# A change to a kernel

A Trainium2 kernel in raw Bass for eight cores. Each change is traced through the code before it is run; then its result is given, and at the end why.

## The inputs

From the reference program:

~~~python
kernel_name = 'mk_sandwich_d1_jaxref_1024_8fa582'
~~~

The reference program's inputs, by name, type and shape, before any split over the cores:

~~~text
L0_attn_x: float32 [8, 4096, 1024]
L0_ffn_slot_init: float32 [64, 1024]
L0_ffn_w1: float32 [2048, 512]
L0_ffn_b1: float32 [512]
L0_ffn_w2: float32 [512, 64]
L0_ffn_b2: float32 [64]
L0_ffn_tau: float32 [1]
L0_ffn_Wih: float32 [3072, 1024]
L0_ffn_Whh: float32 [3072, 1024]
L0_ffn_bih: float32 [3072]
L0_ffn_bhh: float32 [3072]
L0_ffn_wq: float32 [1024, 256]
L0_ffn_bq: float32 [256]
L0_ffn_wk: float32 [1024, 256]
L0_ffn_bk: float32 [256]
L0_ffn_wv: float32 [1024, 1024]
L0_ffn_bv: float32 [1024]
L0_ffn_ln_g: float32 [1024]
L0_ffn_ln_b: float32 [1024]
L0_ffn_wvp: float32 [1024, 1024]
L0_ffn_bvp: float32 [1024]
L0_ffn_wo: float32 [1024, 1024]
L0_ffn_bo: float32 [1024]
~~~

## The kernel

This version passes the check below.

~~~python
import numpy as np
import ml_dtypes
import concourse.bass as bass
import concourse.mybir as mybir
from concourse.bass_utils import run_bass_kernel_spmd
from contextlib import ExitStack
F32 = mybir.dt.float32
BF16 = mybir.dt.bfloat16
AF = mybir.ActivationFunctionType
OP = mybir.AluOpType
AX = mybir.AxisListType.X
P = 128
NT = 32
NP = NT // 2
D = 1024
H = 512
NS = 64
DQ = 256
EPS = 1e-5
NCORES = 8
NX1 = 5
NX3 = 8
GC = 4
NW = 2
NMID = 4
NSL = NW + NMID
NCHUNK = 52
NG = NCHUNK // GC
ROWS = ("bhr", "bhz", "bhn", "bir", "biz", "bin", "bv", "bvp", "g", "b", "bo")
NROW = 2 * len(ROWS)
SELECT = {"r": ("bhr", "bir"), "z": ("bhz", "biz"), "hn": ("bhn",), "in": ("bin",), "bv": ("bv",),
          "bvp": ("bvp",), "g": ("g",), "b": ("b",), "bo0": 0, "bo1": 1}
NSEL = len(SELECT)
BY_TILE = ("stats", "make_x1", "cumsum", "sq_c", "scale2", "make_x2", "sq_x", "make_x3", "trans",
           "evac_t", "slot_in")
ORDER = [
    ("hidden_b", -2), ("top", -3), ("sq_x", -1), ("stats", 6), ("sq_c", 1), ("shift", -3),
    ("make_x2", 0), ("trans", -2), ("hidden_a", -2), ("exps", -3), ("weigh", -3), ("scale2", 1),
    ("sq_x", 0), ("cumsum", 2), ("make_x3", -1), ("slot_in", -8), ("slot_in", -7), ("make_x1", 3),
    ("make_x2", 1), ("gelu_b", -2), ("evac_t", -2), ("make_x3", 0), ("gelu_a", -2), ("stats", 7),
    ("sq_c", 2), ("scale2", 2), ("trans", -1), ("logits", -2), ("cumsum", 3), ("evac_t", -1),
    ("make_x1", 4),
]
class Lane:
    def __init__(self, sem):
        self.sem = sem
        self.count = 0
        self.ops = []
        self.reached = {}
    def _need(self, need):
        out = []
        for tok in need:
            if tok is None:
                continue
            sem, val = tok
            if self.reached.get(id(sem), 0) < val:
                self.reached[id(sem)] = val
                out.append(tok)
        return out
    def put(self, fn, *need):
        w = self._need(need)
        self.count += 1
        self.ops.append((w, fn, self.sem, 1))
        return (self.sem, self.count)
    def quiet(self, fn, *need):
        self.ops.append((self._need(need), fn, None, 0))
    def dma(self, sem, fn, *need):
        self.ops.append((self._need(need), fn, sem, 16))
        return (sem, 16)
    def wait(self, *need):
        self.ops.append((self._need(need), None, None, 0))
    def play(self, eng):
        for waits, fn, sem, inc in self.ops:
            for s, v in waits:
                eng.wait_ge(s, v)
            if fn is None:
                continue
            ins = fn(eng)
            if sem is not None:
                ins.then_inc(sem, inc)
def _build():
    nc = bass.Bass("TRN2", target_bir_lowering=False)
    def din(name, shp, dt=F32):
        return nc.dram_tensor(name, shp, dt, kind="ExternalInput").ap()
    x_d = din("x", [NT * P, D])
    out_d = nc.dram_tensor("out", [NT * P, D], F32, kind="ExternalOutput").ap()
    w1a_d = din("w1a", [P, 8 * H])
    w1b_d = din("w1b", [P, 8 * H])
    w2_d = din("w2", [P, 4 * NS])
    b1_d = din("b1", [H])
    b2_d = din("b2", [NS])
    tau_d = din("tau", [1])
    st_d = din("slotT", [P, 8 * NS])
    spk_d = din("slotP", [P, H])
    whh_d = din("whh", [3, P, 8 * D])
    wmid_d = din("wmid", [NG, P, GC * D])
    rows_d = din("rows", [NROW, H])
    bqk_d = din("bqk", [P, 4])
    wbf_d = nc.dram_tensor("wbf", [NG, P, GC * D], BF16, kind="Internal").ap()
    cmat_d = din("c_mat", [P, 4 * P], BF16)
    ce2_d = din("c_e2", [P, NT])
    cps_d = din("c_ps", [P, P])
    csel_d = din("c_sel", [NS, NSEL * P], BF16)
    x_r = x_d.rearrange("(j p) c -> p j c", p=P)
    out_r = out_d.rearrange("(j p) c -> p j c", p=P)
    def row(ap, n, parts):
        return ap.rearrange("(o j) -> o j", o=1).broadcast_to((parts, n))
    es = ExitStack()
    with es:
        sbt = lambda name, shp, dt=F32: es.enter_context(nc.sbuf_tensor(name, shp, dt))
        nsem = [0]
        def sem(name):
            nsem[0] += 1
            return es.enter_context(nc.semaphore(f"{name}_{nsem[0]}"))
        PE, DV, AC, PO = (Lane(sem(n)) for n in ("pe", "dv", "ac", "po"))
        SP = Lane(None)
        sb_x = sbt("sb_x", [P, NT * D])
        cmat = sbt("cmat", [P, 4 * P], BF16)
        c_e2 = sbt("ce2", [P, NT])
        alpha = sbt("alpha", [P, NT * NS], BF16)
        gh = sbt("gh", [P, 3 * H])
        sT = sbt("sT", [P, 8 * NS], BF16)
        w2 = sbt("w2_s", [P, 4 * NS], BF16)
        b2b = sbt("b2b", [P, NS])
        mv = sbt("mv", [P, NT * 2])
        nm = sbt("nm", [P, NT])
        r1 = sbt("r1", [P, NT])
        sq = sbt("sqs", [P, NT])
        s2 = sq
        vr = sbt("vr", [P, NT])
        r3 = vr
        half = sbt("half", [P, 4])
        tmp = sbt("tmp", [P, 8])
        smT = sbt("smT", [P, 8], BF16)
        smf = sbt("smf", [P, 8])
        crow = sbt("crow", [P, H], BF16)
        brow = sbt("brow", [NS, H], BF16)
        csel = sbt("csel", [NS, NSEL * P], BF16)
        tau = sbt("tau_s", [P, 1])
        itau = sbt("itau", [P, 1])
        bn6 = sbt("bn6", [P, 24])
        wsl = sbt("wsl", [P, NW * GC * D], BF16)
        tri, upr, one, eye = (cmat[:, k * P:(k + 1) * P] for k in range(4))
        R0 = es.enter_context(nc.psum_tensor("R0", [P, D], F32))
        R1 = es.enter_context(nc.psum_tensor("R1", [P, D], F32))
        R2 = es.enter_context(nc.psum_tensor("R2", [P, D], F32))
        R3 = es.enter_context(nc.psum_tensor("R3", [P, D], F32))
        RR = [R0, R1, R2, R3]
        SI = R2[:, 0:H]
        XB = R2[:, H:D].bitcast(BF16)
        BA = R3[:, 0:H]
        BB = R3[:, H:D]
        ea = ExitStack()
        sba = lambda name, shp, dt=F32: ea.enter_context(nc.sbuf_tensor(name, shp, dt))
        x1b = sba("x1b", [P, NX1 * D], BF16)
        w1a = sba("w1a_s", [P, 8 * H], BF16)
        junk = sba("junk", [P, D], BF16)
        xT = sba("xT", [P, 8 * 2 * P], BF16)
        htb = sba("htb", [P, 4 * 2 * P], BF16)
        x3b = sba("x3b_s", [P, NX3 * D], BF16)
        Lb = sba("Lb", [P, 2 * 4 * NS])
        db = sba("db", [P, 4 * NS])
        eb = db
        m8 = sba("m8", [P, 2 * 32])
        zb = sba("zb", [P, 4])
        rz = sba("rz", [P, 4])
        w1b = x3b[:, 4 * D:4 * D + 8 * H]
        rowf = x3b[0:NS, 3 * D:4 * D].bitcast(F32)
        b1r = Lb[0:NS, 0:H]
        xtail = sb_x[:, 24 * D:32 * D].bitcast(BF16)
        whh_at = (xtail[:, 0:8 * D], xtail[:, 8 * D:16 * D], wsl[:])
        def xs(j):
            return sb_x[:, j * D:(j + 1) * D]
        def x1s(j):
            return x1b[:, (j % NX1) * D:(j % NX1 + 1) * D]
        def x3s(j):
            return x3b[:, (j % NX3) * D:(j % NX3 + 1) * D]
        xTv = xT[:].rearrange("p (c t k) -> p c t k", t=2, k=P)
        kc = SP.dma(sem("c"), lambda s: s.dma_start(out=cmat[:], in_=cmat_d))
        xin = {}
        def load_x(a, n, *need):
            k = SP.dma(sem("x"), lambda s: s.dma_start(
                out=sb_x[:, a * D:(a + n) * D].rearrange("p (j c) -> p j c", c=D),
                in_=x_r[:, a:a + n, :]), *need)
            for j in range(a, a + n):
                xin[j] = k
        def gdma(name, out, in_, *need):
            return PO.dma(sem(name), lambda g: g.dma_start(out=out, in_=in_), *need)
        kst = gdma("st", sT[:], st_d)
        krz0 = PO.put(lambda g: g.memset(rowf, 0.0))
        khalf = PO.put(lambda g: g.memset(half[:], -0.5))
        kcz = PO.put(lambda g: g.memset(crow[:], 0.0))
        kbz = PO.put(lambda g: g.memset(brow[:], 0.0))
        load_x(0, 2)
        ke2 = SP.dma(sem("e2"), lambda s: s.dma_start(out=c_e2[:], in_=ce2_d))
        ktau = SP.dma(sem("tau"), lambda s: s.dma_start(out=tau[:], in_=row(tau_d, 1, P)))
        kb1 = SP.dma(sem("b1"), lambda s: s.dma_start(out=b1r, in_=row(b1_d, H, NS)))
        kb2 = SP.dma(sem("b2"), lambda s: s.dma_start(out=b2b[:], in_=row(b2_d, NS, P)))
        load_x(2, 2)
        krow = [SP.dma(sem("rows"), lambda s, o=o: s.dma_start(out=rowf[o:o + NROW, :], in_=rows_d), krz0)
                for o in (0, 32)]
        ksel = SP.dma(sem("sel"), lambda s: s.dma_start(out=csel[:], in_=csel_d))
        for a in range(4, 24, 2):
            load_x(a, 2)
        kw1a = gdma("w1a", w1a[:], w1a_d, xin[0])
        kw1b = gdma("w1b", w1b, w1b_d)
        kw2 = gdma("w2", w2[:], w2_d)
        kwh = {}
        t = DV.put(lambda v: v.tensor_reduce(smf[:], sT[:].rearrange("p (c s) -> p c s", s=NS),
                                             axis=AX, op=OP.add), kst)
        ksm = DV.put(lambda v: v.tensor_scalar(smT[:], smf[:], 1.0 / NS, None, op0=OP.mult), t)
        kst1, kr1, kx1, kC, kq, ks2, kx2, kv, kr3, kx3 = ({} for _ in range(10))
        kT, kxT, khA, khB, kgA, kgB, kL, kLe, kmx, kd, ke, kal, ksi, kag = ({} for _ in range(14))
        tt = {}
        def stats(j):
            b = bn6[:, (j % 2) * 12:(j % 2) * 12 + 12]
            DV.put(lambda v: v.bn_stats(b[:, 0:6], sb_x[:, j * D:j * D + H]), xin[j])
            t = DV.put(lambda v: v.bn_stats(b[:, 6:12], sb_x[:, j * D + H:(j + 1) * D]))
            kag[j] = DV.put(lambda v: v.bn_aggr(mv[:, 2 * j:2 * j + 2], b), t)
            n = 2 if j in (1, 3) else 4 if j > 3 and j % 4 == 3 else 0
            if not n:
                return
            a = j - n + 1
            mvp = mv[:, 2 * a:2 * j + 2].rearrange("p (t k) -> p t k", k=2)
            kn = DV.put(lambda v: v.tensor_scalar(nm[:, a:j + 1], mvp[:, :, 0], -1.0, None, op0=OP.mult), kag[j])
            t = PO.put(lambda g: g.tensor_scalar(r1[:, a:j + 1], mvp[:, :, 1], EPS, 1.0,
                                                 op0=OP.add, op1=OP.mult), kag[j])
            kr = PO.put(lambda g: g.tensor_tensor(r1[:, a:j + 1], r1[:, a:j + 1], half[:, 0:n],
                                                  op=OP.pow), t, khalf)
            for q in range(a, j + 1):
                kst1[q], kr1[q] = kn, kr
        def make_x1(j):
            kx1[j] = PO.put(lambda g: g.tensor_scalar(x1s(j), xs(j), nm[:, j:j + 1], r1[:, j:j + 1],
                                                      op0=OP.add, op1=OP.mult),
                            kr1[j], kst1[j], kC.get(j - NX1 + 2))
        def cumsum(j):
            R = RR[j % 2]
            first = j < 2
            if j >= 2:
                for h in range(2):
                    PE.quiet(lambda e, h=h: e.matmul(R[:, h * H:(h + 1) * H], upr, x1s(j - 2)[:, h * H:(h + 1) * H],
                                                     start=False, stop=False, skip_group_check=True),
                             kx1[j - 2], kx2[j - 2], kq[j - 2])
            if j >= 1:
                for h in range(2):
                    PE.quiet(lambda e, h=h: e.matmul(R[:, h * H:(h + 1) * H], one, x1s(j - 1)[:, h * H:(h + 1) * H],
                                                     start=(j == 1), stop=False, skip_group_check=True),
                             kx1[j - 1], kc)
            PE.quiet(lambda e: e.matmul(R[:, 0:H], tri, x1s(j)[:, 0:H], start=(j == 0), stop=True,
                                        skip_group_check=True), kx1[j], kc)
            kC[j] = PE.put(lambda e: e.matmul(R[:, H:D], tri, x1s(j)[:, H:D], start=(j == 0), stop=True,
                                              skip_group_check=True))
        def sq_c(j):
            kq[j] = AC.put(lambda a: a.activation(junk[:], RR[j % 2][:], AF.Square, scale=1.0 / 32.0,
                                                  accum_out=sq[:, j:j + 1]), kC[j], tt.get("junk"))
            tt["junk"] = kq[j]
        def scale2(j):
            t = PO.put(lambda g: g.tensor_tensor(s2[:, j:j + 1], sq[:, j:j + 1], c_e2[:, j:j + 1], op=OP.add),
                       kq[j], ke2)
            ks2[j] = PO.put(lambda g: g.tensor_tensor(s2[:, j:j + 1], s2[:, j:j + 1], half[:, 0:1], op=OP.pow), t)
        def make_x2(j):
            kx2[j] = DV.put(lambda v: v.scalar_tensor_tensor(xs(j), RR[j % 2][:], s2[:, j:j + 1], xs(j),
                                                             op0=OP.mult, op1=OP.add), ks2[j], kx1[j])
        def sq_x(j):
            kv[j] = AC.put(lambda a: a.activation(junk[:], xs(j), AF.Square, bias=nm[:, j:j + 1],
                                                  accum_out=vr[:, j:j + 1]), kx2[j], tt.get("junk"))
            tt["junk"] = kv[j]
        def make_x3(j):
            t = PO.put(lambda g: g.tensor_scalar(r3[:, j:j + 1], vr[:, j:j + 1], 1.0 / D, EPS,
                                                 op0=OP.mult, op1=OP.add), kv[j])
            t = PO.put(lambda g: g.tensor_tensor(r3[:, j:j + 1], r3[:, j:j + 1], half[:, 0:1], op=OP.pow), t)
            kx3[j] = PO.put(lambda g: g.tensor_scalar(x3s(j), xs(j), nm[:, j:j + 1], r3[:, j:j + 1],
                                                      op0=OP.add, op1=OP.mult),
                            t, kx2[j], ksi.get(j - NX3), kT.get(j - NX3), kc0 if 4 <= j < NX3 else None,
                            *(kbr if j == 3 else ()))
        def trans(j):
            for dc in range(8):
                fn = lambda e, dc=dc: e.transpose(XB[:, dc * P:(dc + 1) * P],
                                                  x3s(j)[:, dc * P:(dc + 1) * P], eye)
                if dc < 7:
                    PE.quiet(fn, kx3[j], kxT.get(j - 1))
                else:
                    kT[j] = PE.put(fn)
        def evac_t(j):
            kxT[j] = DV.put(lambda v: v.tensor_copy(xTv[:, :, j % 2, :],
                                                    XB.rearrange("p (c k) -> p c k", k=P)),
                            kT[j], khA.get(j // 2 - 1), khB.get(j // 2 - 1))
        def hidden(i, bank, jcs, out, *need):
            for q, jc in enumerate(jcs):
                ob = bank[:, q * 2 * P:(q + 1) * 2 * P]
                for dc in range(8):
                    PE.quiet(lambda e, jc=jc, dc=dc, ob=ob, q=q: e.matmul(
                        ob, w1a[:, dc * H + jc * P:dc * H + (jc + 1) * P],
                        xT[:, dc * 2 * P:(dc + 1) * 2 * P], start=(q == 0 and dc == 0), stop=False,
                        skip_group_check=True), kxT[2 * i], kxT[2 * i + 1], kw1a, *need)
                out[i] = PE.put(lambda e, jc=jc, ob=ob: e.matmul(
                    ob, crow[:, jc * P:(jc + 1) * P], one.unsqueeze(1).broadcast_to((P, 2, P)),
                    start=False, stop=True, skip_group_check=True), *kcr)
        def hidden_a(i):
            hidden(i, BA, (0, 1), khA, kLe.get(i - 1))
        def hidden_b(i):
            hidden(i, BB, (2, 3), khB, kgB.get(i - 1), tt.get("ghB"))
        def gelu_a(i):
            kgA[i] = AC.put(lambda a: a.activation(htb[:, 0:H], BA, AF.Gelu), khA[i], kL.get(i - 1))
        def gelu_b(i):
            kgB[i] = AC.put(lambda a: a.activation(htb[:, H:D], BB, AF.Gelu), khB[i], kL.get(i - 1))
        def logits(i):
            for t2 in range(2):
                for jc in range(4):
                    fn = lambda e, t2=t2, jc=jc: e.matmul(
                        BA[:, t2 * NS:(t2 + 1) * NS], htb[:, jc * 2 * P + t2 * P:jc * 2 * P + (t2 + 1) * P],
                        w2[:, jc * NS:(jc + 1) * NS], start=(t2 == 0 and jc == 0), stop=(jc == 3),
                        skip_group_check=True)
                    if t2 == 1 and jc == 3:
                        kL[i] = PE.put(fn)
                    else:
                        PE.quiet(fn, kgA[i], kgB[i], kw2)
        def Lg(k):
            return Lb[:, (k % 2) * 4 * NS:(k % 2 + 1) * 4 * NS]
        def m8g(k, r):
            v = m8[:, (k % 2) * 32:(k % 2 + 1) * 32].rearrange("p (t k) -> p t k", k=8)
            return v[:, :, r:r + 1].broadcast_to((P, 4, NS))
        def by4(ap):
            return ap.rearrange("p (t s) -> p t s", s=NS)
        def top(i):
            k, o = i // 2, (i % 2) * 2 * NS
            lo = Lg(k)[:, o:o + 2 * NS]
            kLe[i] = DV.put(lambda v: v.tensor_tensor(
                lo.rearrange("p (t s) -> p t s", s=NS), BA[:, 0:2 * NS].rearrange("p (t s) -> p t s", s=NS),
                b2b[:].unsqueeze(1).broadcast_to((P, 2, NS)), op=OP.add), kL[i], kb2, kal.get(4 * k - 5))
            for t2 in range(2):
                q = (k % 2) * 32 + (i % 2) * 16 + 8 * t2
                kmx[i] = DV.put(lambda v, t2=t2, q=q: v.max(out=m8[:, q:q + 8], in_=lo[:, t2 * NS:(t2 + 1) * NS]),
                                kLe[i])
        def shift(i):
            if i % 2:
                k = i // 2
                kd[k] = DV.put(lambda v: v.tensor_tensor(by4(db[:]), by4(Lg(k)), m8g(k, 0), op=OP.subtract),
                               kmx[i], ke.get(k - 1))
        def exps(i):
            if i % 2:
                k = i // 2
                AC.quiet(lambda a: a.preload_act_table(AF.Exp))
                ke[k] = AC.put(lambda a: a.activation(eb[:], db[:], AF.Exp, scale=itau[:]), kd[k], kit,
                               kal.get(4 * k - 1))
                if k < NT // 4 - 1:
                    AC.quiet(lambda a: a.preload_act_table(AF.Gelu))
        def weigh(i):
            if i % 2:
                k = i // 2
                m = DV.put(lambda v: v.tensor_tensor(by4(Lg(k)), by4(Lg(k)), m8g(k, 7), op=OP.is_ge), kd[k])
                t = DV.put(lambda v: v.tensor_tensor(eb[:], eb[:], Lg(k), op=OP.mult), ke[k], m)
                t = DV.put(lambda v: v.tensor_reduce(zb[:], by4(eb[:]), axis=AX, op=OP.add), t)
                t = DV.put(lambda v: v.reciprocal(rz[:], zb[:]), t)
                t = DV.put(lambda v: v.tensor_tensor(
                    by4(alpha[:, 4 * k * NS:4 * (k + 1) * NS]), by4(eb[:]),
                    rz[:].unsqueeze(2).broadcast_to((P, 4, NS)), op=OP.mult), t)
                for q in range(4 * k, 4 * k + 4):
                    kal[q] = t
        def slot_in(j):
            for dc in range(8):
                fn = lambda e, dc=dc: e.matmul(SI[:, dc * NS:(dc + 1) * NS], x3s(j)[:, dc * P:(dc + 1) * P],
                                               alpha[:, j * NS:(j + 1) * NS], start=(j == 0 and dc == 0),
                                               stop=(j == NT - 1), skip_group_check=True)
                if dc < 7:
                    PE.quiet(fn, kal[j], kx3[j])
                else:
                    ksi[j] = PE.put(fn)
        kgh = {}
        def add_rows(out, what, first=True, *need):
            k = list(SELECT).index(what)
            return PE.put(lambda e: e.matmul(out, csel[:, k * P:(k + 1) * P], brow[:], start=first, stop=False,
                                             skip_group_check=True), ksel, *kbr, *need)
        def gate_h(g, bank, *need):
            add_rows(bank, ("r", "z", "hn")[g], True, *need)
            for dc in range(8):
                for h in range(2):
                    fn = lambda e, dc=dc, h=h: e.matmul(
                        bank[h * NS:(h + 1) * NS, :], sT[:, dc * NS:(dc + 1) * NS],
                        whh_at[g][:, dc * D + h * H:dc * D + (h + 1) * H], start=False, stop=(dc == 7),
                        skip_group_check=True)
                    if dc == 7 and h == 1:
                        t = PE.put(fn)
                    else:
                        PE.quiet(fn, kwh[g], kst, *need)
            kgh[g] = AC.put(lambda a: a.activation(gh[:, g * H:(g + 1) * H], bank, AF.Identity), t)
            return t
        def const_sum():
            for dc in range(8):
                fn = lambda e, dc=dc: e.matmul(
                    SI[0:NS, :], smT[:, dc:dc + 1].broadcast_to((P, NS)), w1b[:, dc * H:(dc + 1) * H],
                    start=(dc == 0), stop=(dc == 7))
                if dc < 7:
                    PE.quiet(fn, kw1b, ksm)
            return PE.put(fn)
        def const_row():
            t = DV.put(lambda v: v.tensor_tensor(b1r, SI[0:NS, :], b1r, op=OP.add), kc0, kb1)
            a = DV.put(lambda v: v.tensor_copy(crow[0:1, :], b1r[0:1, :]), t, kcz)
            h = DV.put(lambda v: v.tensor_copy(htb[32:33, 0:H], b1r[32:33, :]), t)
            b = DV.put(lambda v: v.tensor_tensor(crow[32:33, :], b1r[32:33, :], htb[32:33, 0:H], op=OP.subtract),
                       h, kcz)
            return a, b
        def bias_rows():
            a = DV.put(lambda v: v.tensor_copy(brow[0:32, :], rowf[0:32, :]), kbz, *krow)
            h = DV.put(lambda v: v.tensor_copy(htb[32:64, H:D], rowf[32:64, :]), *krow)
            b = DV.put(lambda v: v.tensor_tensor(brow[32:64, :], rowf[32:64, :], htb[32:64, H:D], op=OP.subtract),
                       h, kbz)
            return a, b
        def tau_row():
            t = DV.put(lambda v: v.tensor_reduce(tmp[:, 0:1], tau[:], axis=AX, op=OP.max,
                                                 apply_absolute_value=True), ktau)
            t = DV.put(lambda v: v.tensor_scalar(tmp[:, 1:2], tmp[:, 0:1], 0.1, None, op0=OP.add), t)
            return DV.put(lambda v: v.reciprocal(itau[:], tmp[:, 1:2]), t)
        AC.quiet(lambda a: a.preload_act_table(AF.Gelu))
        STAGE = dict(stats=stats, make_x1=make_x1, cumsum=cumsum, sq_c=sq_c, scale2=scale2, make_x2=make_x2,
                     sq_x=sq_x, make_x3=make_x3, trans=trans, evac_t=evac_t, slot_in=slot_in, hidden_a=hidden_a,
                     hidden_b=hidden_b, gelu_a=gelu_a, gelu_b=gelu_b, logits=logits, top=top, shift=shift,
                     exps=exps, weigh=weigh)
        WHH_AT = {1: 0, 3: 1, 5: 2}
        GATE_AT = {5: 0, 8: 1, 11: 2}
        CAST_AT = {8: (2,), 9: (3,), 10: (4,), 11: (5,), 12: (7, 9), 13: (11,), 14: (6,)}
        def slot(g):
            w = g % NSL
            return (wsl[:, w * GC * D:(w + 1) * GC * D] if w < NW else
                    msl[:, (w - NW) * GC * D:(w - NW + 1) * GC * D])
        DN = R1[:, 0:NS]
        def weight_sum(tiles):
            for j in tiles:
                t = PE.put(lambda e, j=j: e.matmul(DN, one, alpha[:, j * NS:(j + 1) * NS], start=(j == 0),
                                                   stop=(j == NT - 1), skip_group_check=True), kal[j], kx2[NT - 1])
            return t
        tw = {}
        kcast = {}
        for i in range(-4, NP + 6):
            if i in GATE_AT:
                g = GATE_AT[i]
                t = gate_h(g, BB, kgB[i - 3])
                tt["ghB"] = kgh[g]
                if g < 2:
                    load_x(24 + 4 * g, 2, t)
                    load_x(26 + 4 * g, 2, t)
                else:
                    tt["slots"] = t
            if i == 1:
                kbr = bias_rows()
                kit = tau_row()
            if i == 2:
                kc0 = const_sum()
                kcr = const_row()
            if i in WHH_AT:
                g = WHH_AT[i]
                kwh[g] = gdma("whh", whh_at[g], whh_d[g], *((kc0,) if g == 2 else ()))
            if i in CAST_AT:
                for g in CAST_AT[i]:
                    kcast[g] = gdma("cast", wbf_d[g], wmid_d[g])
            if i == 12:
                for g in range(NW):
                    tw[g] = gdma("wm", slot(g), wmid_d[g], tt["slots"])
            if i == NP + 2:
                weight_sum(range(0, NT - 4))
            if i == NP + 3:
                kdn = weight_sum(range(NT - 4, NT))
            for name, off in ORDER:
                n = 2 * i + off if name in BY_TILE else i + off
                if 0 <= n < (NT if name in BY_TILE else NP):
                    STAGE[name](n)
        ea.close()
        em = ExitStack()
        sbm = lambda name, shp, dt=F32: em.enter_context(nc.sbuf_tensor(name, shp, dt))
        msl = sbm("msl", [P, NMID * GC * D], BF16)
        spk = sbm("spk", [P, H])
        c_ps = sbm("cps", [P, P])
        aT = sbm("aT", [P, NP * P], BF16)
        siT = sbm("siT", [P, H], BF16)
        svd = sbm("svd", [P, D], BF16)
        snb = svd[:, 0:H]
        snT = svd[:, H:D]
        vb = siT
        svT = sbm("svT", [P, 8 * 2 * NS], BF16)
        svf = wsl[:, 4 * D:6 * D].bitcast(F32)
        dnr = sbm("dnr", [P, NS])
        qd = sbm("qd", [P, 2 * P], BF16)
        kTs = sbm("kTs", [P, 2 * NS], BF16)
        bqk = sbm("bqk_s", [P, 4])
        ebd = sbm("ebd", [P, P], BF16)
        ebT = sbm("ebT", [P, P], BF16)
        sm = sbm("smx", [P, 16])
        st3 = sbm("st3", [P, 4])
        last_c = kC[NT - 1]
        last_h = khA[NP - 1]
        last_l = kL[NP - 1]
        last_si = ksi[NT - 1]
        last_al = kal[NT - 1]
        last_sqx = kv[NT - 1]
        after_ab = (last_h, last_l, last_si, last_al, last_c, last_sqx)
        kuse = {}
        def wch(c):
            return slot(c // GC)[:, (c % GC) * D:(c % GC + 1) * D]
        def fetch(g):
            free = ((kuse[GC * (g - NSL) + GC - 1],) if g >= NSL else (last_c,) if g == NW else
                    (last_c, last_h) if g == NW + 1 else (last_h, last_l, last_sqx) if g == NW + 2 else after_ab)
            if g in kcast:
                tw[g] = SP.dma(sem("w"), lambda e: e.dma_start(out=slot(g), in_=wbf_d[g]), kcast[g], *free)
            else:
                tw[g] = gdma("w", slot(g), wmid_d[g], *free)
        for g in range(NW, NSL):
            fetch(g)
        stream = iter(range(NSL, NG))
        def feed(n):
            for _ in range(n):
                g = next(stream, None)
                if g is not None:
                    fetch(g)
        kspk = SP.dma(sem("spk"), lambda e: e.dma_start(out=spk[:], in_=spk_d), *after_ab)
        kps = SP.dma(sem("ps"), lambda e: e.dma_start(out=c_ps[:], in_=cps_d), *after_ab)
        kbqk = SP.dma(sem("bqk"), lambda e: e.dma_start(out=bqk[:], in_=bqk_d), *after_ab)
        t = DV.put(lambda v: v.tensor_scalar(dnr[:], DN, 1e-8, None, op0=OP.add), kdn, *after_ab)
        t = DV.put(lambda v: v.reciprocal(dnr[:], dnr[:]), t)
        ksiT = DV.put(lambda v: v.tensor_tensor(
            siT[:].rearrange("p (c s) -> p c s", s=NS), SI.rearrange("p (c s) -> p c s", s=NS),
            dnr[:].unsqueeze(1).broadcast_to((P, 8, NS)), op=OP.mult), t, last_si)
        AC.quiet(lambda a: a.preload_act_table(AF.Exp), last_al)
        kebd = DV.put(lambda v: v.memset(ebd[:], 0.0))
        def proj(bank, lhs, c0, klhs, rows, *need):
            if rows:
                add_rows(bank, rows, True, *need)
            for dc in range(8):
                for h in range(2):
                    fn = lambda e, dc=dc, h=h: e.matmul(
                        bank[h * NS:(h + 1) * NS, :], lhs[:, dc * NS:(dc + 1) * NS],
                        wch(c0 + dc)[:, h * H:(h + 1) * H], start=(dc == 0 and not rows), stop=(dc == 7),
                        skip_group_check=True)
                    if h == 1:
                        kuse[c0 + dc] = PE.put(fn)
                    else:
                        PE.quiet(fn, tw[(c0 + dc) // GC], klhs, *need)
            return kuse[c0 + 7]
        G_R, G_Z, G_N = BA, BB, R0[:, 0:H]
        kr = proj(G_R, siT, 0, ksiT, None, kLe[NP - 1])
        feed(2)
        pr = gh[:, 0:H]
        pz = gh[:, H:D]
        hn = gh[:, D:D + H]
        t = DV.put(lambda v: v.tensor_tensor(pr, G_R, pr, op=OP.add), kr, kgh[0])
        t = AC.put(lambda a: a.activation(pr, pr, AF.Tanh, scale=0.5), t)
        khn = DV.put(lambda v: v.scalar_tensor_tensor(hn, pr, 1.0, hn, op0=OP.add, op1=OP.mult), t, kgh[2])
        kz = proj(G_Z, siT, 8, ksiT, None, kgB[NP - 1])
        feed(2)
        t = DV.put(lambda v: v.tensor_tensor(pz, G_Z, pz, op=OP.add), kz, kgh[1])
        kzt = AC.put(lambda a: a.activation(pz, pz, AF.Tanh, scale=0.5), t)
        kzs = DV.put(lambda v: v.scalar_tensor_tensor(spk[:], pz, 1.0, spk[:], op0=OP.add, op1=OP.mult), kzt, kspk)
        komz = DV.put(lambda v: v.tensor_scalar(pz, pz, -0.5, 0.5, op0=OP.mult, op1=OP.add), kzs)
        kaT = {}
        def alpha_t(q):
            PT = R0[:, H:D].bitcast(BF16)
            for k in range(4):
                fn = lambda e, k=k: e.transpose(PT[:, k * P:(k + 1) * P],
                                                alpha[:, (4 * q + k) * P:(4 * q + k + 1) * P], eye)
                if k < 3:
                    PE.quiet(fn, kal[8 * q + 7], kx2[NT - 2], kaT.get(q - 1))
                else:
                    t = PE.put(fn)
            kaT[q] = AC.put(lambda a: a.activation(aT[:, 4 * q * P:4 * (q + 1) * P], PT[:, 0:4 * P], AF.Identity),
                            t, *after_ab)
        for q in range(4):
            alpha_t(q)
        kn = proj(G_N, siT, 16, ksiT, "in", kx2[NT - 2])
        feed(2)
        t = DV.put(lambda v: v.scalar_tensor_tensor(hn, hn, 0.5, G_N, op0=OP.mult, op1=OP.add), kn, khn)
        kgn = t
        t = AC.put(lambda a: a.activation(hn, hn, AF.Tanh), t)
        t = DV.put(lambda v: v.tensor_tensor(hn, hn, pz, op=OP.mult), t, komz)
        ksn = DV.put(lambda v: v.scalar_tensor_tensor(snb, spk[:], 0.5, hn, op0=OP.mult, op1=OP.add), t, kzs, *after_ab)
        ksnf = DV.put(lambda v: v.scalar_tensor_tensor(hn, spk[:], 0.5, hn, op0=OP.mult, op1=OP.add), ksn)
        def turn(dst, src, ksrc, dup=1):
            for k in range(4):
                fn = lambda e, k=k: e.transpose(XB[:, k * P:(k + 1) * P], src[:, k * P:(k + 1) * P], eye)
                if k < 3:
                    PE.quiet(fn, ksrc, *tt["xb"])
                else:
                    t = PE.put(fn)
            xv = XB[:, 0:4 * P].rearrange("p (k h s) -> p k h s", h=2, s=NS)
            view = lambda u: dst.rearrange("p (h k u s) -> p k h u s", h=2, k=4, u=dup)[:, :, :, u, :]
            tt["xb"] = [DV.put(lambda v: v.tensor_copy(view(0), xv), t)]
            if dup == 2:
                tt["xb"].append(AC.put(lambda a: a.activation(view(1), xv, AF.Identity), t, tt["xb"][0]))
            return tt["xb"]
        tt["xb"] = [kxT[NT - 1]]
        ksnT = turn(snT, snb, ksn)
        QK = R0[:, 0:H]
        for m in range(4):
            for dc in range(8):
                c = 24 + dc // 2
                o = (dc % 2) * H + m * P
                fn = lambda e, m=m, dc=dc, c=c, o=o: e.matmul(
                    QK[:, m * NS:(m + 1) * NS], wch(c)[:, o:o + P], snT[:, dc * NS:(dc + 1) * NS],
                    start=(m == 0 and dc == 0), stop=(dc == 7), skip_group_check=True)
                if m == 3 and dc % 2 == 1:
                    kuse[c] = PE.put(fn)
                else:
                    PE.quiet(fn, tw[c // GC], *ksnT, kgn)
        kqk = kuse[27]
        feed(1)
        for kc2 in range(2):
            tq = DV.put(lambda v, k=kc2: v.tensor_scalar(
                qd[:, k * P:(k + 1) * P].rearrange("p (u s) -> p u s", s=NS),
                QK[:, k * NS:(k + 1) * NS].unsqueeze(1).broadcast_to((P, 2, NS)), bqk[:, k:k + 1], 1.0 / 16.0,
                op0=OP.add, op1=OP.mult), kqk, kbqk)
            tk = DV.put(lambda v, k=kc2: v.tensor_scalar(
                kTs[:, k * NS:(k + 1) * NS], QK[:, (2 + k) * NS:(3 + k) * NS], bqk[:, 2 + k:3 + k], None,
                op0=OP.add), kqk, kbqk)
        SC = R1[:, H:H + NS]
        for k in range(2):
            fn = lambda e, k=k: e.matmul(SC, qd[:, k * P:(k + 1) * P], kTs[:, k * NS:(k + 1) * NS],
                                         start=(k == 0), stop=(k == 1))
            if k == 0:
                PE.quiet(fn, tq, tk, kx2[NT - 1])
            else:
                t = PE.put(fn)
        t = DV.put(lambda v: v.tensor_reduce(sm[:, 0:1], SC, axis=AX, op=OP.max), t)
        t = DV.put(lambda v: v.tensor_scalar(sm[:, 1:2], sm[:, 0:1], -1.0, None, op0=OP.mult), t)
        for h in range(2):
            te = AC.put(lambda a, h=h: a.activation(
                ebd[h * NS:(h + 1) * NS, h * NS:(h + 1) * NS], SC[h * NS:(h + 1) * NS, :], AF.Exp,
                bias=sm[h * NS:(h + 1) * NS, 1:2], accum_out=sm[h * NS:(h + 1) * NS, 2:3]), t, kebd)
        krz = DV.put(lambda v: v.reciprocal(sm[:, 3:4], sm[:, 2:3]), te)
        t = PE.put(lambda e: e.transpose(XB[:, 0:P], ebd[:], eye), te, *tt["xb"])
        kebT = DV.put(lambda v: v.tensor_copy(ebT[:], XB[:, 0:P]), t)
        tt["xb"] = [kebT]
        kvp = proj(BA, snT, 28, ksnT[0], "bv", kr, khn)
        feed(2)
        kvb = AC.put(lambda a: a.activation(vb[:], BA, AF.Identity), kvp, kn)
        kav = PE.put(lambda e: e.matmul(BB, ebT[:], vb[:], start=True, stop=True), kebT, kvb, kzt)
        GB, BB2 = SI, R1[:, 0:H]
        kgg = add_rows(GB, "g", True, ksiT)
        kgg = add_rows(BB2, "b", True, ksiT)
        yv = pr
        t = DV.put(lambda v: v.scalar_tensor_tensor(yv, BB, sm[:, 3:4], hn, op0=OP.mult, op1=OP.add), kav, krz, ksnf)
        t = DV.put(lambda v: v.bn_stats(bn6[:, 0:6], yv), t)
        t = DV.put(lambda v: v.bn_aggr(st3[:, 0:2], bn6[:, 0:6]), t)
        t = DV.put(lambda v: v.tensor_tensor(st3[:, 2:3], st3[:, 0:1], st3[:, 0:1], op=OP.mult), t)
        PSM = R1[:, H:H + 3]
        t = PE.put(lambda e: e.matmul(PSM, c_ps[:], st3[:, 0:3], start=True, stop=True), t, kps)
        t = DV.put(lambda v: v.tensor_copy(sm[:, 4:7], PSM), t)
        ta = DV.put(lambda v: v.tensor_scalar(sm[:, 7:8], sm[:, 4:5], -1.0, None, op0=OP.mult), t)
        tb_ = DV.put(lambda v: v.scalar_tensor_tensor(sm[:, 8:9], sm[:, 4:5], sm[:, 7:8], sm[:, 6:7],
                                                      op0=OP.mult, op1=OP.add), ta)
        t = DV.put(lambda v: v.scalar_tensor_tensor(sm[:, 9:10], sm[:, 5:6], EPS, sm[:, 8:9],
                                                    op0=OP.add, op1=OP.add), tb_)
        kyr = PO.put(lambda g: g.tensor_tensor(sm[:, 10:11], sm[:, 9:10], half[:, 0:1], op=OP.pow), t)
        t = DV.put(lambda v: v.scalar_tensor_tensor(yv, yv, sm[:, 7:8], GB, op0=OP.add, op1=OP.mult), ta, kgg)
        kyn = DV.put(lambda v: v.scalar_tensor_tensor(snb, yv, sm[:, 10:11], BB2, op0=OP.mult, op1=OP.add),
                     t, kyr, kgg)
        kynT = turn(siT[:], snb, kyn)
        ksv = proj(BA, siT, 36, kynT[0], "bvp", kvb)
        feed(1)
        ksvb = AC.put(lambda a: a.activation(vb[:], BA, AF.Identity), ksv)
        ksvT = turn(svT[:], vb, ksvb, dup=2)
        S2 = R0
        for h in range(2):
            add_rows(S2[:, h * H:(h + 1) * H], f"bo{h}", True, tk, kaT[3])
        for dc in range(8):
            for h in range(2):
                fn = lambda e, dc=dc, h=h: e.matmul(
                    S2[:, h * H:(h + 1) * H], svT[:, dc * P:(dc + 1) * P], wch(44 + dc)[:, h * H:(h + 1) * H],
                    start=False, stop=(dc == 7), skip_group_check=True)
                if dc == 7 and h == 1:
                    ks2v = PE.put(fn)
                else:
                    PE.quiet(fn, tw[(44 + dc) // GC], *ksvT)
        t = AC.put(lambda a: a.activation(svf, S2[:], AF.Identity, accum_out=sm[:, 11:12]), ks2v, *after_ab)
        t = DV.put(lambda v: v.tensor_scalar(sm[:, 12:13], sm[:, 11:12], -1.0 / D, None, op0=OP.mult), t)
        ksvd = DV.put(lambda v: v.tensor_scalar(svd[:], svf, sm[:, 12:13], None, op0=OP.add), t)
        kP, kf = {}, {}
        sout = []
        for j in range(NT + 1):
            if j < NT:
                R = RR[j % 4]
                r = (j % 2) * NS
                for h in range(2):
                    fn = lambda e, h=h, R=R, r=r, j=j: e.matmul(
                        R[:, h * H:(h + 1) * H], aT[r:r + NS, (j // 2) * P:(j // 2 + 1) * P],
                        svd[r:r + NS, h * H:(h + 1) * H], start=True, stop=True)
                    if h == 0:
                        PE.quiet(fn, ksvd, kaT[j // 8], kf.get(j - 4))
                    else:
                        kP[j] = PE.put(fn)
                junk2 = svT
                t = AC.put(lambda a, R=R, j=j: a.activation(junk2[:], R[:], AF.Square, scale=1.0 / 32.0,
                                                            accum_out=sq[:, j:j + 1]),
                           kP[j], tt["junk"] if j else ks2v)
                tt["junk"] = t
                t = PO.put(lambda g, j=j: g.tensor_scalar(s2[:, j:j + 1], sq[:, j:j + 1], EPS, 1.0,
                                                          op0=OP.add, op1=OP.mult), t)
                ks2[j] = PO.put(lambda g, j=j: g.tensor_tensor(s2[:, j:j + 1], s2[:, j:j + 1], half[:, 0:1],
                                                               op=OP.pow), t)
                kf[j] = DV.put(lambda v, R=R, j=j: v.scalar_tensor_tensor(
                    xs(j), R[:], s2[:, j:j + 1], xs(j), op0=OP.mult, op1=OP.add), ks2[j])
                sout.append(SP.dma(sem("out"), lambda s, j=j: s.dma_start(out=out_r[:, j, :], in_=xs(j)), kf[j]))
        SP.wait(*sout)
        em.close()
        blk = es.enter_context(nc.Block())
        @blk.sync
        def _(s):
            SP.play(s)
        @blk.gpsimd
        def _(g):
            PO.play(g)
        @blk.vector
        def _(v):
            DV.play(v)
        @blk.scalar
        def _(a):
            AC.play(a)
        @blk.tensor
        def _(e):
            PE.play(e)
    return nc
def _consts():
    tri = np.triu(np.ones((P, P)))
    cm = np.concatenate([tri, np.ones((P, P)) - tri, np.ones((P, P)), np.eye(P)], axis=1)
    t = np.arange(NT * P, dtype=np.float64).reshape(NT, P).T
    e2 = (EPS * (t + 1.0) ** 2).astype(np.float32)
    k = np.arange(P) % NS
    ps = (0.5 * (k[:, None] == k[None, :])).astype(np.float32)
    sel = np.zeros((NS, NSEL, P))
    for k, what in enumerate(SELECT.values()):
        for base in (0, 32):
            if isinstance(what, int):
                sel[base + 2 * ROWS.index("bo") + what, k, :] = 1.0
                continue
            for name in what:
                for h in range(2):
                    sel[base + 2 * ROWS.index(name) + h, k, h * NS:(h + 1) * NS] = 1.0
    sel = sel.reshape(NS, NSEL * P).astype(ml_dtypes.bfloat16)
    return cm.astype(ml_dtypes.bfloat16), np.ascontiguousarray(e2), ps, sel
def _chunks(w):
    return np.ascontiguousarray(w.reshape(8, P, w.shape[1]))
def kernel(**inputs):
    nc = _build()
    f = {k.replace("L0_ffn_", ""): np.ascontiguousarray(np.asarray(v, dtype=np.float32))
         for k, v in inputs.items()}
    x = f["L0_attn_x"]
    cm, e2, ps, sel = _consts()
    pm = lambda w: np.ascontiguousarray(w.reshape(-1, P, w.shape[1]).transpose(1, 0, 2).reshape(P, -1))
    wihT = f["Wih"].T
    whhT = f["Whh"].T
    wqk = np.concatenate([f["wq"], f["wk"]], axis=1)
    wmid = np.concatenate(
        [_chunks(np.ascontiguousarray(wihT[:, g * D:(g + 1) * D])) for g in range(3)]
        + [wqk.reshape(4, 2, P, H).transpose(0, 2, 1, 3).reshape(4, P, D)]
        + [_chunks(f[k]) for k in ("wv", "wvp", "wo")], axis=0)
    shared = {
        "w1a": pm(f["w1"][:D]), "w1b": pm(f["w1"][D:]), "w2": pm(f["w2"]),
        "b1": f["b1"], "b2": f["b2"], "tau": f["tau"],
        "slotT": pm(np.ascontiguousarray(f["slot_init"].T)),
        "slotP": np.concatenate([f["slot_init"][:, :H], f["slot_init"][:, H:]], axis=0),
        "whh": np.stack([pm(np.ascontiguousarray(whhT[:, g * D:(g + 1) * D])) for g in range(3)]),
        "wmid": np.ascontiguousarray(wmid.reshape(NG, GC, P, D).transpose(0, 2, 1, 3)).reshape(NG, P, GC * D),
        "rows": np.concatenate([f["bhh"], f["bih"]] + [f[k] for k in ("bv", "bvp", "ln_g", "ln_b", "bo")])
        .reshape(NROW, H),
        "bqk": np.ascontiguousarray(np.concatenate([f["bq"].reshape(2, P), f["bk"].reshape(2, P)]).T),
        "c_mat": cm, "c_e2": e2, "c_ps": ps, "c_sel": sel,
    }
    in_maps = [dict(shared, x=np.ascontiguousarray(x[c])) for c in range(NCORES)]
    res = run_bass_kernel_spmd(nc, in_maps, core_ids=list(range(NCORES)))
    return np.stack([r["out"] for r in res.results], axis=0)
~~~

## The check

Each version is built for the chip and then run in the instruction-level simulator with its race detector on. The run must end, and the outputs must be finite and agree with the reference within bounds. A version can fail by a data race, a semaphore race, a deadlock, NaN or inf, wrong values, a read of memory that it has not written, or a refusal by the build. The simulator fills memory that was never written with NaN and refuses most reads of bytes that still belong to an earlier tile.

## Change 1, to the kernel above

~~~diff
--- before.py
+++ after.py
@@ -19,11 +19,13 @@
 EPS = 1e-5
 NCORES = 8
 NX1 = 5
+NPAIRED = 12
 NX3 = 8
 GC = 4
 NW = 2
-NMID = 4
-NSL = NW + NMID
+NC = 1
+NMID = 3
+NSL = NW + NC + NMID
 NCHUNK = 52
 NG = NCHUNK // GC
 ROWS = ("bhr", "bhz", "bhn", "bir", "biz", "bin", "bv", "bvp", "g", "b", "bo")
@@ -96,7 +98,6 @@
     wmid_d = din("wmid", [NG, P, GC * D])
     rows_d = din("rows", [NROW, H])
     bqk_d = din("bqk", [P, 4])
-    wbf_d = nc.dram_tensor("wbf", [NG, P, GC * D], BF16, kind="Internal").ap()
     cmat_d = din("c_mat", [P, 4 * P], BF16)
     ce2_d = din("c_e2", [P, NT])
     cps_d = din("c_ps", [P, P])
@@ -140,6 +141,7 @@
         itau = sbt("itau", [P, 1])
         bn6 = sbt("bn6", [P, 24])
         wsl = sbt("wsl", [P, NW * GC * D], BF16)
+        x1b = sbt("x1b", [P, NX1 * D], BF16)
         tri, upr, one, eye = (cmat[:, k * P:(k + 1) * P] for k in range(4))
         R0 = es.enter_context(nc.psum_tensor("R0", [P, D], F32))
         R1 = es.enter_context(nc.psum_tensor("R1", [P, D], F32))
@@ -152,7 +154,6 @@
         BB = R3[:, H:D]
         ea = ExitStack()
         sba = lambda name, shp, dt=F32: ea.enter_context(nc.sbuf_tensor(name, shp, dt))
-        x1b = sba("x1b", [P, NX1 * D], BF16)
         w1a = sba("w1a_s", [P, 8 * H], BF16)
         junk = sba("junk", [P, D], BF16)
         xT = sba("xT", [P, 8 * 2 * P], BF16)
@@ -176,7 +177,6 @@
         def x3s(j):
             return x3b[:, (j % NX3) * D:(j % NX3 + 1) * D]
         xTv = xT[:].rearrange("p (c t k) -> p c t k", t=2, k=P)
-        kc = SP.dma(sem("c"), lambda s: s.dma_start(out=cmat[:], in_=cmat_d))
         xin = {}
         def load_x(a, n, *need):
             k = SP.dma(sem("x"), lambda s: s.dma_start(
@@ -186,25 +186,28 @@
                 xin[j] = k
         def gdma(name, out, in_, *need):
             return PO.dma(sem(name), lambda g: g.dma_start(out=out, in_=in_), *need)
+        def adma(name, out, in_, *need):
+            return AC.dma(sem(name), lambda a: a.dma_start(out=out, in_=in_), *need)
+        load_x(0, 2)
+        load_x(2, 2)
         kst = gdma("st", sT[:], st_d)
         krz0 = PO.put(lambda g: g.memset(rowf, 0.0))
         khalf = PO.put(lambda g: g.memset(half[:], -0.5))
         kcz = PO.put(lambda g: g.memset(crow[:], 0.0))
         kbz = PO.put(lambda g: g.memset(brow[:], 0.0))
-        load_x(0, 2)
-        ke2 = SP.dma(sem("e2"), lambda s: s.dma_start(out=c_e2[:], in_=ce2_d))
-        ktau = SP.dma(sem("tau"), lambda s: s.dma_start(out=tau[:], in_=row(tau_d, 1, P)))
-        kb1 = SP.dma(sem("b1"), lambda s: s.dma_start(out=b1r, in_=row(b1_d, H, NS)))
-        kb2 = SP.dma(sem("b2"), lambda s: s.dma_start(out=b2b[:], in_=row(b2_d, NS, P)))
-        load_x(2, 2)
-        krow = [SP.dma(sem("rows"), lambda s, o=o: s.dma_start(out=rowf[o:o + NROW, :], in_=rows_d), krz0)
-                for o in (0, 32)]
-        ksel = SP.dma(sem("sel"), lambda s: s.dma_start(out=csel[:], in_=csel_d))
-        for a in range(4, 24, 2):
-            load_x(a, 2)
+        kc = adma("c", cmat[:], cmat_d)
+        ke2 = adma("e2", c_e2[:], ce2_d)
+        krow = [adma("rows", rowf[o:o + NROW, :], rows_d, krz0) for o in (0, 32)]
+        ktau = adma("tau", tau[:], row(tau_d, 1, P), xin[0])
+        kb1 = adma("b1", b1r, row(b1_d, H, NS))
+        kb2 = adma("b2", b2b[:], row(b2_d, NS, P))
+        ksel = adma("sel", csel[:], csel_d, xin[2])
         kw1a = gdma("w1a", w1a[:], w1a_d, xin[0])
         kw1b = gdma("w1b", w1b, w1b_d)
         kw2 = gdma("w2", w2[:], w2_d)
+        load_x(4, 2, kw1a)
+        for a in range(6, 24, 2):
+            load_x(a, 2)
         kwh = {}
         t = DV.put(lambda v: v.tensor_reduce(smf[:], sT[:].rearrange("p (c s) -> p c s", s=NS),
                                              axis=AX, op=OP.add), kst)
@@ -217,7 +220,7 @@
             DV.put(lambda v: v.bn_stats(b[:, 0:6], sb_x[:, j * D:j * D + H]), xin[j])
             t = DV.put(lambda v: v.bn_stats(b[:, 6:12], sb_x[:, j * D + H:(j + 1) * D]))
             kag[j] = DV.put(lambda v: v.bn_aggr(mv[:, 2 * j:2 * j + 2], b), t)
-            n = 2 if j in (1, 3) else 4 if j > 3 and j % 4 == 3 else 0
+            n = (2 if j % 2 else 0) if j < NPAIRED else (4 if j % 4 == 3 else 0)
             if not n:
                 return
             a = j - n + 1
@@ -417,12 +420,11 @@
                      hidden_b=hidden_b, gelu_a=gelu_a, gelu_b=gelu_b, logits=logits, top=top, shift=shift,
                      exps=exps, weigh=weigh)
         WHH_AT = {1: 0, 3: 1, 5: 2}
-        GATE_AT = {5: 0, 8: 1, 11: 2}
-        CAST_AT = {8: (2,), 9: (3,), 10: (4,), 11: (5,), 12: (7, 9), 13: (11,), 14: (6,)}
+        GATE_AT = {5: 0, 7: 1, 9: 2}
         def slot(g):
             w = g % NSL
-            return (wsl[:, w * GC * D:(w + 1) * GC * D] if w < NW else
-                    msl[:, (w - NW) * GC * D:(w - NW + 1) * GC * D])
+            ten, k = (wsl, w) if w < NW else (x1b, 0) if w == NW else (msl, w - NW - NC)
+            return ten[:, k * GC * D:(k + 1) * GC * D]
         DN = R1[:, 0:NS]
         def weight_sum(tiles):
             for j in tiles:
@@ -430,7 +432,6 @@
                                                    stop=(j == NT - 1), skip_group_check=True), kal[j], kx2[NT - 1])
             return t
         tw = {}
-        kcast = {}
         for i in range(-4, NP + 6):
             if i in GATE_AT:
                 g = GATE_AT[i]
@@ -450,17 +451,25 @@
             if i in WHH_AT:
                 g = WHH_AT[i]
                 kwh[g] = gdma("whh", whh_at[g], whh_d[g], *((kc0,) if g == 2 else ()))
-            if i in CAST_AT:
-                for g in CAST_AT[i]:
-                    kcast[g] = gdma("cast", wbf_d[g], wmid_d[g])
-            if i == 12:
+            if i == 10:
                 for g in range(NW):
                     tw[g] = gdma("wm", slot(g), wmid_d[g], tt["slots"])
+            if i == NP:
+                tw[NW] = gdma("wm", slot(NW), wmid_d[NW], kC[NT - 1])
             if i == NP + 2:
                 weight_sum(range(0, NT - 4))
             if i == NP + 3:
                 kdn = weight_sum(range(NT - 4, NT))
             for name, off in ORDER:
+                if name == "stats" and 2 * i + 4 < NPAIRED:
+                    continue
+                if name == "stats" and 2 * i + 4 == NPAIRED:
+                    off -= 2
+                if (name, off) == ORDER[-1]:
+                    for j in ((2 * i + 4, 2 * i + 5) if 2 * i + 4 < NPAIRED else
+                              (NPAIRED + 2, NPAIRED + 3) if 2 * i + 4 == NPAIRED else ()):
+                        if j >= 0:
+                            stats(j)
                 n = 2 * i + off if name in BY_TILE else i + off
                 if 0 <= n < (NT if name in BY_TILE else NP):
                     STAGE[name](n)
@@ -476,7 +485,7 @@
         snb = svd[:, 0:H]
         snT = svd[:, H:D]
         vb = siT
-        svT = sbm("svT", [P, 8 * 2 * NS], BF16)
+        svT = x1b[:, 4 * D:5 * D]
         svf = wsl[:, 4 * D:6 * D].bitcast(F32)
         dnr = sbm("dnr", [P, NS])
         qd = sbm("qd", [P, 2 * P], BF16)
@@ -497,13 +506,10 @@
         def wch(c):
             return slot(c // GC)[:, (c % GC) * D:(c % GC + 1) * D]
         def fetch(g):
-            free = ((kuse[GC * (g - NSL) + GC - 1],) if g >= NSL else (last_c,) if g == NW else
-                    (last_c, last_h) if g == NW + 1 else (last_h, last_l, last_sqx) if g == NW + 2 else after_ab)
-            if g in kcast:
-                tw[g] = SP.dma(sem("w"), lambda e: e.dma_start(out=slot(g), in_=wbf_d[g]), kcast[g], *free)
-            else:
-                tw[g] = gdma("w", slot(g), wmid_d[g], *free)
-        for g in range(NW, NSL):
+            free = ((kuse[GC * (g - NSL) + GC - 1],) if g >= NSL else
+                    (last_h,) if g == NW + NC else (last_h, last_l, last_sqx) if g == NW + NC + 1 else after_ab)
+            tw[g] = gdma("w", slot(g), wmid_d[g], *free)
+        for g in range(NW + NC, NSL):
             fetch(g)
         stream = iter(range(NSL, NG))
         def feed(n):
@@ -655,7 +661,7 @@
         ksv = proj(BA, siT, 36, kynT[0], "bvp", kvb)
         feed(1)
         ksvb = AC.put(lambda a: a.activation(vb[:], BA, AF.Identity), ksv)
-        ksvT = turn(svT[:], vb, ksvb, dup=2)
+        ksvT = turn(svT, vb, ksvb, dup=2)
         S2 = R0
         for h in range(2):
             add_rows(S2[:, h * H:(h + 1) * H], f"bo{h}", True, tk, kaT[3])
@@ -686,7 +692,7 @@
                     else:
                         kP[j] = PE.put(fn)
                 junk2 = svT
-                t = AC.put(lambda a, R=R, j=j: a.activation(junk2[:], R[:], AF.Square, scale=1.0 / 32.0,
+                t = AC.put(lambda a, R=R, j=j: a.activation(junk2, R[:], AF.Square, scale=1.0 / 32.0,
                                                             accum_out=sq[:, j:j + 1]),
                            kP[j], tt["junk"] if j else ks2v)
                 tt["junk"] = t
~~~

### Trace

1. Hunks in order.
- Constants: NPAIRED=12, NC=1, NMID=3; NSL stays 2+1+3=6.
- `wbf_d`, `CAST_AT`, `kcast` removed; weight fetches are casting `gdma`.
- `x1b` moves from `ea` to the persistent stack.
- Prologue: `cmat`, `c_e2`, `rows`, `tau`, `b1`, `b2`, `csel` move to the ACT queue (`adma`); `load_x(4, 2, kw1a)`.
- `stats`: pairs for j<12, fours after.
- `GATE_AT` {5,7,9}; slot 2 is `x1b[:, 0:4D]`; `wm` loads at i=10; `tw[2]` at i=16.
- ORDER loop: `stats` reissued.
- `svT = x1b[:, 4D:5D]`; new `free` tuples in `fetch`.

2. Prologue. Can the waits form a cycle? SP issues x0, x2, then waits `kw1a`; POOL issues `w1a` after `xin[0]`; ACT waits `krz0` (POOL memset, unconditional), `xin[0]`, `xin[2]`. No cycle. ACT DMAs are same-dtype: `cmat`, `csel` bf16 to bf16, the rest fp32. The Trainium skill, "DMA: Bandwidth & Descriptors", makes ACT an HWDGE issuer and casts GpSimd-only; the casting loads stay on `gdma`. Each DMA keeps its own semaphore, and consumers still name `kc`, `ke2`, `krow`, `kb1`, `ksel`.

3. Stats schedule. For i≤3 (2i+4<12) both ORDER `stats` entries are skipped, and `stats(2i+4)`, `stats(2i+5)` are issued just before `("make_x1", 4)`: i=-2 gives 0,1; i=3 gives 10,11. At i=4, off becomes 4,5: stats 12,13, then 14,15 at the end. From i=5: 16,17 onward, 30,31 at i=12. Each tile once. `make_x1(2i+4)` finds `kr1`: i=-2 tile 0 (pair 0,1), i=4 tile 12 after `stats(15)` closes 12..15; `make_x1(11)` early in i=4 uses the pair of i=3. `xin[24..27]` exist from i=5, `xin[28..31]` from i=7, needed from i=9. No missing key.

4. `bn6` reuse. `stats(j+2)` overwrites the half that `bn_aggr(j)` read, same engine. New run at i=4 end/i=5: stats 14,15, `nm` op waiting `kag[15]`, then `top`, stats 16. With pairs at i≤3, `bn_aggr(j+1)` waits on `t`, a DV count above `kag[j]`, and odd j are followed by `nm` waiting `kag[j]`. At i=4: stats 12, 13 then 14: `kag[13]` waited past `kag[12]`. `stats(15)` writes half 1 read by `kag[13]`: `bn_aggr(14)` waits a later count. Closed.

5. Gates. `gate_h(1)` at i=7 needs `kwh[1]` (i=3), `kgB[4]` (issued i=6, gelu_b off -2). `gate_h(2)` at i=9 needs `kwh[2]` (i=5), `kgB[6]`. `hidden_b(i-2)` then waits `tt["ghB"]`. Tail loads wait `t`; `tw[0..1]` into `wsl` at i=10 wait `tt["slots"]` from i=9. All defined and ordered.

6. `tw[2]` at i=16 into `x1b[0:4D]` waits `kC[31]`, issued at i=14 (cumsum off 3). Readers of `x1b` are only `cumsum` matmuls; matmuls complete in order, so `kC[31]` covers them; writers `make_x1` precede via `kx1[31]`. POOL blocking: `kC[31]` needs only POOL work of i≤14. Second trip, g=8, waits `kuse[11]`, the last reader of chunks 8..11. `svT` at columns 4D..5D is disjoint from the slot; `turn` writes it long after `last_c` through `ksvb`.

7. New aliasing of `em` over `ea`. `ea` offsets, bytes per partition, now without `x1b`: w1a 0–8192, junk 8192–10240, xT 10240–14336, htb 14336–16384, x3b 16384–32768, Lb 32768–34816, db to 35840, m8, zb, rz to about 36130. `msl` is 3×8192=24576: g=3 at 0–8192, g=4 at 8192–16384, g=5 at 16384–24576. Before the change `msl` began on x1b (10240): slot g=3 covered 8192–16384 of that layout and so on, with matching waits.

8. g=3 overlays w1a and waits `(last_h,)` = `khA[15]`. w1a is read by both `hidden_a` and `hidden_b`. Which is issued last? In ORDER `("hidden_b", -2)` is first, `("hidden_a", -2)` later, both at i=17; `khA[15]` is after `hidden_b(15)` on PE. In-order matmul completion covers it.

9. g=4 overlays junk, xT, htb and waits `last_h`, `last_l`, `last_sqx`. xT readers: hidden matmuls, covered by `khA[15]`; writer `evac_t(31)` precedes via `kxT`. htb: `logits(15)` = `last_l`, which waited on both gelus. junk: last writer is `sq_x(31)` at i=16 (off -1), after `sq_c(31)` at i=15, chained by `tt["junk"]`. Covered.

10. g=5 overlays x3b slots 0–3 and waits `after_ab`, including `last_si`, after all transposes on PE. Covered.

11. The rest of `em` shifts. Offsets: spk 24576–26624, c_ps –27136, aT –31232, siT –32256, svd –34304, dnr –34560, qd –35072, kTs –35328, bqk –35344, ebd next (about 35344–35600), ebT, sm, st3 to about 35950. Before, the total was 32768+..., with `ebd` at 45584+ over the old db (45056–46080): the same region, since both shifts are 10240 (msl −8192, svT −2048). For tensors before svT the shift is 8192 against 10240, so spk..svd sit 2048 higher relative to `ea`. spk, c_ps, aT writes wait `after_ab`; `ksiT` follows the `dnr` chain that waited `after_ab`; `snb` waits `after_ab`; svd now reaches Lb (32768+), whose last reader `weigh(15)` is under `last_al`; `snT` follows `ksn`. `ebd` memset follows DV ops that waited `last_al`, the last db reader. All ordered.

12. Removed block: the cast DMAs and their `kcast` waits go; fetches read `wmid_d`, an input, so no DRAM order is lost. All fetches now block POOL. Could POOL stall needed work? Fetch waits are PE tokens `kuse`; the POOL compute `kyr` is issued after `feed(2)` following `kvp`. Stream: g=6,7 after kr (kuse 3,7), 8,9 after kz (11,15), 10,11 after kn (19,23), 12 after QK (27). All precede in PE order and do not need `kyr`. The fetches 3–5 follow all main-loop POOL work. No cycle.

13. Stale-name reads. Slot 2 is read as `x1b`, written by DMA under `x1b`; `svT` written by `turn` fully (both views) before reads; `junk2` passes an AP like `svf`. `turn(svT,...)` rearranges 1024 columns: 2·4·2·64. The final `junk2` write waits `ks2v` for j=0, the last reader of svT.

14. Space. Persistent grows 10240, `ea` shrinks 10240; `em` shrinks 10240 too. Peaks are unchanged.

15. Early ordering of `x3b`/`w1b`: `make_x3(4..7)` still waits `kc0`, `make_x3(3)` waits `kbr`. `gelu` writes to htb after `const_row`: `hidden` waits `kcr`; `bias_rows` precedes `const_row` on DV whose ops wait later counts. `kb1` writes Lb before `top`, which follows `kcr`. Unchanged in tokens. `trans` uses `eye` after PE already waited `kc` in `cumsum`.

16. Weighing. No fault was found. The riskiest new access is the g=3 fetch over `w1a`, closed by `(last_h,) if g == NW + NC` with `hidden_a` issued after `hidden_b`; next is `tw[NW]` over `x1b`, closed by `kC[NT - 1]`. Residual risk lies in allocator padding and a race detector view of quiet matmuls. The version is expected to pass.

Verdict before the run: it passes the check (chance of passing: 85 in 100).

### Result

The version passed the check. It also gave the right result on a Trainium2 chip.

## Why change 1 passed

A near version read memory that it had not written, or went out of bounds:

~~~text
RuntimeError: Attempt to read data for sbuf tensor msl (id: 41) accessed memory that's potentially conflicting with
  - x1b (line 154, 
~~~

From that version to this one (the hunks that bear on the fault; 3 others are left out):

~~~diff
--- before.py
+++ after.py
@@ -24,6 +24,7 @@
 GC = 4
 NW = 2
-NMID = 4
-NSL = NW + NMID
+NC = 1
+NMID = 3
+NSL = NW + NC + NMID
 NCHUNK = 52
 NG = NCHUNK // GC
@@ -141,4 +142,5 @@
         bn6 = sbt("bn6", [P, 24])
         wsl = sbt("wsl", [P, NW * GC * D], BF16)
+        x1b = sbt("x1b", [P, NX1 * D], BF16)
         tri, upr, one, eye = (cmat[:, k * P:(k + 1) * P] for k in range(4))
         R0 = es.enter_context(nc.psum_tensor("R0", [P, D], F32))
@@ -153,5 +155,4 @@
         ea = ExitStack()
         sba = lambda name, shp, dt=F32: ea.enter_context(nc.sbuf_tensor(name, shp, dt))
-        x1b = sba("x1b", [P, NX1 * D], BF16)
         w1a = sba("w1a_s", [P, 8 * H], BF16)
         junk = sba("junk", [P, D], BF16)
@@ -423,6 +424,6 @@
         def slot(g):
             w = g % NSL
-            return (wsl[:, w * GC * D:(w + 1) * GC * D] if w < NW else
-                    msl[:, (w - NW) * GC * D:(w - NW + 1) * GC * D])
+            ten, k = (wsl, w) if w < NW else (x1b, 0) if w == NW else (msl, w - NW - NC)
+            return ten[:, k * GC * D:(k + 1) * GC * D]
         DN = R1[:, 0:NS]
         def weight_sum(tiles):
@@ -455,5 +456,5 @@
                     tw[g] = gdma("wm", slot(g), wmid_d[g], tt["slots"])
             if i == NP:
-                tw[NW] = gdma("wm", x1b[:, 0:GC * D], wmid_d[NW], kC[NT - 1])
+                tw[NW] = gdma("wm", slot(NW), wmid_d[NW], kC[NT - 1])
             if i == NP + 2:
                 weight_sum(range(0, NT - 4))
@@ -507,7 +508,7 @@
         def fetch(g):
             free = ((kuse[GC * (g - NSL) + GC - 1],) if g >= NSL else
-                    (last_c, last_h) if g == NW + 1 else (last_h, last_l, last_sqx) if g == NW + 2 else after_ab)
+                    (last_h,) if g == NW + NC else (last_h, last_l, last_sqx) if g == NW + NC + 1 else after_ab)
             tw[g] = gdma("w", slot(g), wmid_d[g], *free)
-        for g in range(NW + 1, NSL):
+        for g in range(NW + NC, NSL):
             fetch(g)
         stream = iter(range(NSL, NG))
~~~

One easy place to break was the early load of weight group 2 at `i == NP`. The rule comes from the check and the near version's message: the simulator refuses most reads under one tensor's name of bytes that still belong to another.

In the near version the load wrote `x1b[:, 0:GC * D]`, while `slot(g)` returned `msl[:, (w - NW) * GC * D:...]` for w = 2. With `x1b` first in `ea` and `msl` first in `em`, these are likely the same 8192 bytes per partition. `for g in range(NW + 1, NSL)` skipped group 2, so nothing wrote them as `msl` before group 2 was read. The message names `msl` against `x1b`; the refused read is likely the first matmul of `proj(G_Z, siT, 8, ...)` on chunk 8.

Here `x1b = sbt("x1b", ...)` outlives `ea.close()`, and `(x1b, 0) if w == NW` gives the load `slot(NW)` and the reader `wch(c)` one name. The load waits `kC[NT - 1]`, the last `cumsum` matmul; the Trainium skill, "TensorE: Matmul & The Clock Gate", states that matmuls end in program order. In the original kernel `msl` also lay over `x1b`, but `fetch(2)` wrote `slot(g)` under `msl` after `last_c`. The near version's behaviour on a chip is not shown.

The trace in hindsight. The forecast was right. Step 13 decided it: slot 2 is written and read as `x1b`; steps 6 and 8–10 closed the overlay waits. Step 7's "slot g=3 covered 8192–16384 of that layout" is correct: g=2 took 0–8192. Step 11's "`ebd` at 45584+ over the old db (45056–46080)" is correct too: 32768+2048+512+4096+1024+2048+2048+256+512+256+16 = 45584 holds. Steps 7 to 11 and 14 rested on unpadded stack allocation, which is not printed. Step 16 ranked the g=3 fetch above the slot 2 load, where the near version broke. The pass settles the doubts on padding and quiet matmuls.

To carry over. When a load into a later phase's buffer is moved ahead of the close of a scoped allocation, check that the DMA writes the same tensor name that the later reader slices, and that this tensor is still allocated at the read.
